# A change to a kernel

A Trainium2 kernel in Tile. Each change is traced through the code before it is run; then its result is given, and at the end why.

## The inputs

The reference program's inputs, by name, type and shape:

~~~text
L0_attn_x: float32 [8, 512, 128]
L0_attn_Wq: float32 [128, 128]
L0_attn_Wk: float32 [128, 128]
L0_attn_Wv: float32 [128, 1024]
L0_attn_Wo: float32 [1024, 128]
L0_ffn_w_gate: float32 [128, 8]
L0_ffn_c_fc: float32 [8, 128, 384]
L0_ffn_c_proj: float32 [8, 192, 128]
L1_attn_Wq: float32 [128, 128]
L1_attn_Wk: float32 [128, 128]
L1_attn_Wv: float32 [128, 128]
L1_attn_Wb: float32 [4, 128]
L1_attn_Wdec: float32 [4, 128]
L1_attn_Wmix: float32 [4, 128]
L1_attn_mix_bias: float32 [4]
L1_attn_wq_conv: float32 [128, 4]
L1_attn_wk_conv: float32 [128, 4]
L1_attn_wv_conv: float32 [128, 4]
L1_attn_onorm_w: float32 [32]
L1_attn_Wo: float32 [128, 128]
L1_ffn_wqkv: float32 [2, 128, 1536]
L1_ffn_q_scale: float32 [2, 64]
L1_ffn_k_scale: float32 [2, 64]
L1_ffn_wo: float32 [2, 512, 128]
L1_ffn_ln_g: float32 [2, 128]
L1_ffn_ln_b: float32 [2, 128]
L1_ffn_w1: float32 [2, 128, 682]
L1_ffn_b1: float32 [2, 682]
L1_ffn_w2: float32 [2, 341, 128]
L1_ffn_b2: float32 [2, 128]
~~~

## The kernel

This version passes the check below. Parts that the changes do not touch are left out, as marked.

~~~python
from contextlib import ExitStack
import numpy as np
import concourse.bass as bass
import concourse.tile as tile
from concourse import mybir
from concourse.masks import make_identity
F32 = mybir.dt.float32
F32R = mybir.dt.float32r
BF16 = mybir.dt.bfloat16
I32 = mybir.dt.int32
AF = mybir.ActivationFunctionType
ALU = mybir.AluOpType
AX = mybir.AxisListType
PSUM = bass.MemoryType.PSUM
DRAM = bass.MemoryType.DRAM
P = 128
B, T, D = 8, 512, 128
N = B * T
NT = N // P
TPB = T // P
NEG = -1.0e30
def bc(ap, axis, n):
    u = ap.unsqueeze(axis)
    shape = list(u.shape)
    shape[axis] = n
    return u.to_broadcast(shape)
def strided(ap, dims):
    return bass.AP(tensor=ap.tensor, offset=ap.offset, ap=[list(ap.ap[0])] + [list(d) for d in dims])
class Consts:
    def __init__(self, nc, pool):
        self.ident = pool.tile([P, P], F32, name="ident")
        make_identity(nc, self.ident)
        self.ones = pool.tile([P, P], F32, name="ones")
        nc.vector.memset(self.ones, 1.0)
def rsqrt(nc, pool, v, tag):
    r = pool.tile(list(v.shape), F32, name=f"rsq_{tag}", tag=f"rsq{len(v.shape)}")
    h = pool.tile(list(v.shape), F32, name=f"rsh_{tag}", tag=f"rsh{len(v.shape)}")
    nc.scalar.activation(r, v, AF.Sqrt)
    nc.vector.reciprocal(r, r)
    nc.vector.tensor_tensor(h, r, r, ALU.mult)
    nc.vector.tensor_tensor(h, h, v, ALU.mult)
    nc.vector.tensor_scalar(h, h, -0.5, 1.5, ALU.mult, ALU.add)
    nc.vector.tensor_tensor(v, r, h, ALU.mult)
def layernorm_tokens(nc, pool, src, dst, tiles, tag):
    n = len(tiles)
    t0 = tiles[0]
    st = pool.tile([P, n, nc.vector.BN_STATS_DIM], F32, name=f"lnst_{tag}", tag="lnst")
    mv = pool.tile([P, n, 2], F32, name=f"lnmv_{tag}", tag="lnmv")
# ... lines 49 to 51 left out
    rs = pool.tile([P, n], F32, name=f"lnrs_{tag}", tag="lnrs")
# ... lines 53 to 56 left out
def moe_route(nc, pool, psum, psum2, cst, xn, xnT, w_gate, tab):
    E, CAP = 8, 512
    wg = pool.tile([P, E], F32, name="wg")
    nc.sync.dma_start(out=wg, in_=w_gate)
    lg_ps = psum.tile([P, NT, E], F32, name="lg_ps", tag="w")
    for t in range(NT):
        nc.tensor.matmul(lg_ps[:, t, :], lhsT=xnT[:, t * P : (t + 1) * P], rhs=wg, start=True, stop=True)
    lg = pool.tile([P, NT, E], F32, name="lg")
    nc.vector.tensor_copy(lg, lg_ps)
    mx = pool.tile([P, NT], F32, name="r_mx")
    nc.vector.tensor_reduce(mx, lg, AX.X, ALU.max)
    p = pool.tile([P, NT, E], F32, name="r_p")
    nc.vector.tensor_tensor(p, lg, bc(mx, 2, E), ALU.subtract)
    nc.scalar.activation(p, p, AF.Exp)
    sm = pool.tile([P, NT], F32, name="r_sm")
    nc.vector.tensor_reduce(sm, p, AX.X, ALU.add)
    nc.vector.reciprocal(sm, sm)
    nc.vector.tensor_tensor(p, p, bc(sm, 2, E), ALU.mult)
    rank = pool.tile([P, NT, E], F32, name="r_rank")
    nc.vector.memset(rank, 0.0)
    tmp = pool.tile([P, NT, E], F32, name="r_tmp")
    key = lg
    nc.vector.tensor_tensor(key, lg, bc(mx, 2, E), ALU.subtract)
    nc.vector.tensor_scalar(tmp, p, float(np.finfo(np.float32).tiny), None, ALU.is_ge)
    nc.vector.tensor_tensor(key, key, tmp, ALU.mult)
# ... lines 82 to 92 left out
    msk = pool.tile([P, NT, E], F32, name="r_msk")
    nc.vector.tensor_scalar(msk, rank, 2.0, None, ALU.is_lt)
    before = pool.tile([P, P], F32, name="before")
# ... lines 96 to 100 left out
    pre_ps = psum.tile([P, NT, E], F32, name="pre_ps", tag="w")
    nc.tensor.matmul(pre_ps.rearrange("p t e -> p (t e)"), lhsT=before, rhs=mskf, start=True, stop=True)
    cnt_ps = psum2.tile([P, NT, E], F32, name="cnt_ps", tag="c")
    nc.tensor.matmul(cnt_ps.rearrange("p t e -> p (t e)"), lhsT=cst.ones, rhs=mskf, start=True, stop=True)
    cnt = pool.tile([P, NT, E], F32, name="r_cnt")
    nc.vector.tensor_copy(cnt, cnt_ps)
    inc = pool.tile([P, NT, E], F32, name="r_inc")
    for e in range(E):
        nc.vector.tensor_tensor_scan(inc[:, :, e], cst.ones[:, 0:NT], cnt[:, :, e], 0.0, ALU.mult, ALU.add)
    pos = pool.tile([P, NT, E], F32, name="r_pos")
# ... lines 111 to 115 left out
    base_i = pool.tile([P, E], I32, name="r_basei")
    nc.gpsimd.iota(base_i, [[CAP, E]], base=0, channel_multiplier=0)
    base = pool.tile([P, E], F32, name="r_base")
# ... lines 119 to 121 left out
    for k in range(2):
        nc.vector.tensor_scalar(msk, rank, float(k), None, ALU.is_equal)
        wk = pool.tile([P, NT], F32, name=f"r_w{k}")
        sl = pool.tile([P, NT], F32, name=f"r_slot{k}")
        vl = pool.tile([P, NT], F32, name=f"r_vl{k}")
# ... lines 127 to 129 left out
        off = pool.tile([P, NT], F32, name=f"r_off{k}")
        nc.vector.tensor_scalar(off, vl, -65536.0, 65536.0, ALU.mult, ALU.add)
        nc.vector.tensor_tensor(off, off, sl, ALU.add)
        si = pool.tile([P, NT], I32, name=f"r_si{k}")
        nc.vector.tensor_copy(si, off)
        nc.vector.tensor_tensor(sl, sl, vl, ALU.mult)
        gi = pool.tile([P, NT], I32, name=f"r_gi{k}")
# ... lines 137 to 149 left out
def moe_experts(nc, pool, psum, cst, tab, tab2, c_fc, c_proj, experts):
    for e in experts:
        cfc = pool.tile([P, 384], F32, name=f"cfc{e}", tag="cfc")
        nc.sync.dma_start(out=cfc, in_=c_fc[e])
        cp0 = pool.tile([P, P], F32, name=f"cp0_{e}", tag="cp0")
        nc.sync.dma_start(out=cp0, in_=c_proj[e, 0:P, :])
        cp1 = pool.tile([64, P], F32, name=f"cp1_{e}", tag="cp1")
        nc.sync.dma_start(out=cp1, in_=c_proj[e, P:192, :])
        rows = slice(e * 512, (e + 1) * 512)
        xe = pool.tile([P, 4, P], F32, name=f"xe{e}", tag="xe")
        nc.sync.dma_start(out=xe, in_=tab[rows, :].rearrange("(t p) d -> p t d", p=P))
        tp = psum.tile([P, 4, P], F32, name=f"xe_ps{e}", tag="w")
        for t in range(4):
            nc.tensor.transpose(tp[:, t, :], xe[:, t, :], cst.ident)
        xeT = pool.tile([P, 512], F32, name=f"xeT{e}", tag="xeT")
        nc.scalar.copy(xeT, tp.rearrange("p t d -> p (t d)"))
        ms = []
        for c0, n in ((0, P), (P, 64)):
            aps = psum.tile([P, 512], F32, name=f"ea{e}_{c0}", tag="w")
            nc.tensor.matmul(aps[:n], lhsT=cfc[:, c0 : c0 + n], rhs=xeT, start=True, stop=True)
            sa = pool.tile([P, 512], F32, name=f"esa{e}_{c0}", tag="esa")
            nc.scalar.activation(sa[:n], aps[:n], AF.Silu)
            gps = psum.tile([P, 512], F32, name=f"eg{e}_{c0}", tag="w")
            nc.tensor.matmul(gps[:n], lhsT=cfc[:, 192 + c0 : 192 + c0 + n], rhs=xeT, start=True, stop=True)
            m = pool.tile([P, 512], F32, name=f"em{e}_{c0}", tag=f"em{c0}")
            nc.vector.tensor_tensor(m[:n], gps[:n], sa[:n], ALU.mult)
            ms.append(m)
        ops = psum.tile([P, 4, P], F32, name=f"eo{e}", tag="w")
# ... lines 178 to 181 left out
        oe = pool.tile([P, 4, P], F32, name=f"oe{e}", tag="xe")
        nc.vector.tensor_copy(oe, ops)
        nc.scalar.dma_start(out=tab2[rows, :].rearrange("(t p) d -> p t d", p=P), in_=oe)
def moe_combine(nc, pool, tab2, wts, gidx, gate, groups):
    for q in groups:
        for t in range(4 * q, 4 * q + 4):
            gs = []
            for k in range(2):
                g = pool.tile([P, P], F32, name=f"g{k}_{t}", tag=f"g{k}")
# ... lines 191 to 203 left out
class Attn0:
    def __init__(self, nc, ctx, tc, cst, wpool, dram, zeros, ones, Wq, Wk, Wv, Wo):
        self.nc, self.cst = nc, cst
        self.wqk = wpool.tile([P, 2, P], F32, name="wqk0")
        nc.sync.dma_start(out=self.wqk[:, 0, :], in_=Wq)
        nc.sync.dma_start(out=self.wqk[:, 1, :], in_=Wk)
        self.wv = wpool.tile([P, 1024], F32, name="wv0")
        self.wo = wpool.tile([P, 8, P], F32, name="wo0")
# ... lines 212 to 218 left out
        self.mask = wpool.tile([P, 512], BF16, name="mask0")
# ... lines 220 to 229 left out
        maskT = wpool.tile([P, P], F32, name="maskT0")
# ... lines 231 to 240 left out
        self.maskT = wpool.tile([P, P], BF16, name="maskT0b")
        nc.vector.tensor_copy(self.maskT, maskT)
        self.identb = wpool.tile([P, P], BF16, name="ident0b")
        nc.vector.tensor_copy(self.identb, cst.ident)
        self.qk_d, self.m_d = [], []
        for n in range(2):
            m_d = dram.tile([2, 8, T], F32, name=f"m_d{n}")
            self.m_d.append(m_d)
            self.qk_d.append([])
            for m in range(2):
                d = dram.tile([P, 4, T], F32, name=f"qk_d{n}_{m}")
                nc.sync.dma_start(out=d[:, 3, :], in_=(zeros, ones)[m])
                self.qk_d[n].append(d)
        self.r_d = [dram.tile([2, 4 * T], F32, name=f"r_d{n}") for n in range(4)]
        self.vp = ctx.enter_context(tc.tile_pool(name="a0v", bufs=2))
        self.qk = ctx.enter_context(tc.tile_pool(name="a0qk", bufs=2))
        self.sk = ctx.enter_context(tc.tile_pool(name="a0sk", bufs=2))
        self.pt = ctx.enter_context(tc.tile_pool(name="a0pt", bufs=2))
        self.cx = ctx.enter_context(tc.tile_pool(name="a0cx", bufs=1))
        self.sm = ctx.enter_context(tc.tile_pool(name="a0sm", bufs=4))
        self.psm = ctx.enter_context(tc.tile_pool(name="a0psm", bufs=2, space=PSUM))
        self.pss = ctx.enter_context(tc.tile_pool(name="a0pss", bufs=3, space=PSUM))
        self.psc = ctx.enter_context(tc.tile_pool(name="a0psc", bufs=2, space=PSUM))
    def values(self, psum, xnT, b, hf):
        nc = self.nc
        vb = self.vp.tile([P, 4, 8, 65], F32, name=f"vb{b}_{hf}", tag="vb")
        nc.gpsimd.memset(vb[:, :, :, 64:65], 1.0)
        for t in range(4):
            ps = psum.tile([P, 512], F32, name=f"v_ps{b}_{t}_{hf}", tag="w")
            nc.tensor.matmul(
                ps,
                lhsT=xnT[:, b * T + t * P : b * T + (t + 1) * P],
                rhs=self.wv[:, hf * 512 : (hf + 1) * 512],
                start=True,
                stop=True,
            )
            nc.scalar.copy(vb[:, t, :, 0:64], ps.rearrange("p (h d) -> p h d", d=64))
        return vb
    def stack(self, psum, xnT, b):
        nc = self.nc
        self.st = []
        for m in range(2):
            hl = self.qk.tile([P, 2, T], F32R, name=f"hl{b}_{m}", tag="hl")
            ps = psum.tile([P, T], F32, name=f"qk_ps{b}_{m}", tag="w")
            nc.tensor.matmul(ps, lhsT=self.wqk[:, m, :], rhs=xnT[:, b * T : (b + 1) * T], start=True, stop=True)
            nc.scalar.copy(hl[:, 0, :], ps)
            nc.vector.tensor_tensor(hl[:, 1, :], ps, hl[:, 0, :], ALU.subtract)
            d = self.qk_d[b % 2][m]
            nc.sync.dma_start(out=d[:, m : m + 2, :], in_=hl.bitcast(F32))
            r = 2 - 2 * m
            nc.sync.dma_start(out=d[:, r, :], in_=hl[:, 0, :].bitcast(F32))
            s = self.sk.tile([P, 4, T], F32R, name=f"{'QK'[m]}S{b}", tag="QK"[m])
            nc.sync.dma_start(
                out=s.bitcast(F32), in_=d.rearrange("p r t -> (p r) t").rearrange("(g p) t -> p g t", p=P)
            )
            self.st.append(s)
        return self.st
    def maxima(self, b, g, st, mxs):
        nc = self.nc
        q, k = st
        for qb in range(4):
            w = (qb + 1) * P
            for i in range(4):
                rows = slice(32 * i, 32 * i + 32)
                s = self.psm.tile([P, 512], F32, name=f"s{b}_{g}_{qb}_{i}", tag="m")
                nc.tensor.matmul(
                    s[:, 0:w], lhsT=q[rows, g, qb * P : (qb + 1) * P], rhs=k[rows, g, 0:w], start=True, stop=True
                )
                jk = self.sm.tile([P, 512], BF16, name=f"jk{b}_{g}_{qb}_{i}", tag="jk", bufs=2)
                h = 4 * (g % 2) + i
                nc.vector.tensor_tensor_reduce(
                    jk[:, 0:w],
                    s[:, 0:w],
                    self.mask[:, 512 - w : 512],
                    1.0,
                    -3.0e38,
                    ALU.add,
                    ALU.max,
                    accum_out=mxs[:, qb, h : h + 1],
                )
    def place_maxima(self, psum, b, hf, st, mxs):
        nc, cst = self.nc, self.cst
        ps = psum.tile([8, T], F32, name=f"m_ps{b}_{hf}", tag="w")
        for qb in range(4):
            nc.tensor.transpose(ps[:, qb * P : (qb + 1) * P], mxs[:, qb, :], cst.ident)
        mh = self.qk.tile([8, 2, T], F32R, name=f"mh{b}_{hf}", tag="hl")
        nc.scalar.activation(mh[:, 0, :], ps, AF.Copy, scale=-1.0)
        nc.vector.scalar_tensor_tensor(mh[:, 1, :], ps, -1.0, mh[:, 0, :], ALU.mult, ALU.subtract)
        d = self.m_d[hf]
        nc.sync.dma_start(out=d.rearrange("s h t -> h s t"), in_=mh.bitcast(F32))
        for k in range(2):
            nc.sync.dma_start(
                out=st[0][4 * k + 3 : P : 32, 2 * hf : 2 * hf + 2].bitcast(F32),
                in_=d[k].rearrange("(g i) t -> i g t", i=4),
            )
    PTC = (0, 512, 1024, 896)
    @staticmethod
    def head(hp, e):
        return 8 * (hp // 4) + hp % 4 + 4 * e
    def probs(self, b, hp, st):
        nc = self.nc
        q, k = st
        pt = self.pt.tile([P, 2, 1280], F32, name=f"pt{b}_{hp}", tag="pt")
        sc = float(8.0**-0.5)
        def block(s, c0, e, j):
            h = self.head(hp, e)
            g, i = h // 4, h % 4
            rows = slice(32 * i, 32 * i + 32)
            w = 512 - j * P
            nc.tensor.matmul(
                s[:, c0 : c0 + w], lhsT=k[rows, g, j * P : (j + 1) * P], rhs=q[rows, g, j * P : T],
                start=True, stop=False,
            )
            nc.tensor.matmul(s[:, c0 : c0 + P], lhsT=self.identb, rhs=self.maskT, start=False, stop=True)
        for e in range(2):
            for n, js in enumerate(((0,), (1, 3))):
                s = self.pss.tile([P, 512], F32, name=f"st{b}_{hp}_{e}_{n}", tag="s")
                for j in js:
                    block(s, self.PTC[j] - 512 * n, e, j)
                nc.scalar.activation(pt[:, e, 512 * n : 512 * n + 512], s, AF.Exp, scale=sc)
        s = self.pss.tile([P, 2, 256], F32, name=f"st{b}_{hp}_2", tag="s")
        for e in range(2):
            block(s.rearrange("p e q -> p (e q)"), 256 * e, e, 2)
        nc.scalar.activation(pt[:, :, 1024:1280], s, AF.Exp, scale=sc)
        return pt
    def weigh(self, b, hp, pt, vb, U):
        nc = self.nc
        for e in range(2):
            h = self.head(hp, e)
            c = self.psc.tile([65, T], F32, name=f"c{b}_{h}", tag="c")
            for j in range(4):
                c0 = self.PTC[j]
                nc.tensor.matmul(
                    c[:, j * P : T],
                    lhsT=vb[:, j, h % 8, :],
                    rhs=pt[:, e, c0 : c0 + T - j * P],
                    start=(j == 0),
                    stop=(j == 3),
                )
            nc.scalar.copy(U[:, 2 * (hp % 2) + e, :], c)
    def normalize(self, b, quad, U):
        nc = self.nc
        d = self.r_d[quad]
        nc.sync.dma_start(out=d[0:1, :].rearrange("o (e t) -> o e t", e=4), in_=U[64:65, :, :])
        rc = self.sm.tile([P, 16], F32, name=f"rc{b}_{quad}", tag="rc")
        nc.sync.dma_start(out=rc, in_=d[0, :].rearrange("(p k) -> p k", p=P))
        nc.vector.reciprocal(rc, rc)
        nc.sync.dma_start(out=d[1, :].rearrange("(p k) -> p k", p=P), in_=rc)
        R = self.cx.tile([64, 4, T], F32, name=f"R{b}_{quad}", tag="R")
        nc.sync.dma_start(out=R, in_=d[1:2, :].rearrange("o (e t) -> o e t", e=4).to_broadcast([64, 4, T]))
        ctxT = self.cx.tile([P, 2, T], F32, name=f"ctxT{b}_{quad}", tag="ctxT", bufs=4)
        for e in range(2):
            for k in range(2):
                nc.gpsimd.tensor_tensor(
                    ctxT[64 * e : 64 * e + 64, k, :], U[0:64, 2 * k + e, :], R[:, 2 * k + e, :], ALU.mult
                )
        return ctxT
    def project(self, psum, b, ctx):
        nc = self.nc
        sps = self.psc.tile([P, 4, P], F32, name=f"so_ps{b}", tag="c")
        for t in range(4):
            for hp in range(8):
                nc.tensor.matmul(
                    sps[:, t, :],
                    lhsT=ctx[hp // 2][:, hp % 2, t * P : (t + 1) * P],
                    rhs=self.wo[:, hp, :],
                    start=(hp == 0),
                    stop=(hp == 7),
                )
        s = self.cx.tile([P, 4, P], F32, name=f"s0_{b}", tag="s0", bufs=4)
        nc.vector.tensor_copy(s, sps)
        return s
    def run(self, psum, xnT, after, extra):
        halves = [(b, hf) for b in range(B) for hf in range(2)]
        steps = [(b, hp) for b in range(B) for hp in range(8)]
        sts, mx, vbs = {}, {}, {}
        def prepare(b, hf, k):
            if k == 0:
                if hf == 0:
                    sts[b] = self.stack(psum, xnT, b)
                mx[b, hf] = self.sm.tile([P, 4, 8], F32, name=f"mxs{b}_{hf}", tag="mxs", bufs=2)
            if k in (1, 2):
                self.maxima(b, 2 * hf + k - 1, sts[b], mx[b, hf])
            if k == 2:
                self.place_maxima(psum, b, hf, sts[b], mx[b, hf])
            if k == 3:
                vbs[b, hf] = self.values(psum, xnT, b, hf)
        for k in range(4):
            prepare(0, 0, k)
        ctx = []
        pt = self.probs(0, 0, sts[0])
        for n, (b, hp) in enumerate(steps):
            cur = pt
            hn = n // 4 + 1
            if n + 1 < len(steps):
                b1, hp1 = steps[n + 1]
                pt = self.probs(b1, hp1, sts[b1])
            if hn < len(halves):
                prepare(*halves[hn], hp % 4)
            if hp % 2 == 0:
                U = self.cx.tile([65, 4, T], F32, name=f"U{b}_{hp}", tag="U", bufs=3)
            self.weigh(b, hp, cur, vbs[b, hp // 4], U)
            if hp % 2 == 1:
                ctx.append(self.normalize(b, hp // 2, U))
            if hp == 7:
                old, ctx = ctx, []
            extra(n)
            if hp == 3 and b > 0:
                after(b - 1, self.project(psum, b - 1, old))
        after(B - 1, self.project(psum, B - 1, old))
def layer0(nc, tc, cst, a, xin, x1, dram):
    with ExitStack() as ctx:
        big = ctx.enter_context(tc.tile_pool(name="l0big", bufs=1))
        psum = ctx.enter_context(tc.tile_pool(name="l0ps", bufs=1, space=PSUM))
        wp = ctx.enter_context(tc.tile_pool(name="l0w", bufs=1))
        rp = ctx.enter_context(tc.tile_pool(name="l0r", bufs=1))
        lp = ctx.enter_context(tc.tile_pool(name="l0ln", bufs=1))
        ep = ctx.enter_context(tc.tile_pool(name="l0e", bufs=1))
        gp = ctx.enter_context(tc.tile_pool(name="l0g", bufs=2))
        xn = big.tile([P, NT, D], F32, name="xn0")
        xnT = big.tile([P, N], F32, name="xnT0")
        zero = ep.tile([P, 4, P], F32, name="zero", tag="xe")
        nc.vector.memset(zero, 0.0)
        ones = ep.tile([P, T], F32, name="one", tag="xeT")
        nc.vector.memset(ones, 1.0)
        tab = dram.tile([4096, D], F32, name="tab")
        tab2 = dram.tile([4096, D], F32, name="tab2")
        for k in range(8):
            nc.gpsimd.dma_start(
                out=tab[k * 512 : (k + 1) * 512, :].rearrange("(p t) d -> p t d", p=P), in_=zero
            )
        for q in range(8):
            nc.sync.dma_start(
                out=xn[:, 4 * q : 4 * q + 4, :], in_=xin[q * T : (q + 1) * T, :].rearrange("(t p) d -> p t d", p=P)
            )
        at = Attn0(
            nc, ctx, tc, cst, wp, dram, zero.rearrange("p t d -> p (t d)"), ones,
            a["L0_attn_Wq"], a["L0_attn_Wk"], a["L0_attn_Wv"], a["L0_attn_Wo"],
        )
        def normalized(q0, q1):
            ts = list(range(4 * q0, 4 * q1))
            layernorm_tokens(nc, lp, xn, xn, ts, f"a{q0}")
            for q in range(q0, q1):
                ps = psum.tile([P, 4, P], F32, name=f"xnT_ps{q}", tag="w")
                for k in range(4):
                    nc.tensor.transpose(ps[:, k, :], xn[:, 4 * q + k, :], cst.ident)
                nc.scalar.copy(xnT[:, q * 512 : (q + 1) * 512], ps.rearrange("p k d -> p (k d)"))
        normalized(0, 1)
        gate = xn
        held = []
        moe = {}
        def extra(n):
            if n == 0:
                normalized(1, 8)
                moe["r"] = moe_route(nc, rp, psum, at.psc, cst, xn, xnT, a["L0_ffn_w_gate"], tab)
            elif 24 <= n < 32:
                moe_experts(nc, ep, psum, cst, tab, tab2, a["L0_ffn_c_fc"], a["L0_ffn_c_proj"], [n - 24])
            elif 32 <= n < 36:
                moe_combine(nc, gp, tab2, *moe["r"], gate, [2 * n - 64, 2 * n - 63])
        def after(b, s):
            held.append((b, s))
            if b < 3:
                return
            for b, s in held:
                xr = gp.tile([P, 4, D], F32, name=f"xr{b}", tag="xr", bufs=1)
                rows = slice(b * T, (b + 1) * T)
                nc.sync.dma_start(out=xr, in_=xin[rows, :].rearrange("(t p) d -> p t d", p=P))
                nc.gpsimd.tensor_tensor(s, s, gate[:, 4 * b : 4 * b + 4, :], ALU.mult)
                nc.gpsimd.tensor_tensor(xr, xr, s, ALU.add)
                nc.sync.dma_start(out=x1[rows, :].rearrange("(t p) d -> p t d", p=P), in_=xr)
            held.clear()
        at.run(psum, xnT, after, extra)
class Delta:
    def __init__(self, nc, wp, psum, cst, a):
        self.nc, self.cst = nc, cst
        self.w = wp.tile([P, 4, 392], F32, name="d_w")
        small = wp.tile([8, P], F32, name="d_small")
        nc.sync.dma_start(out=small[0:4, :], in_=a["L1_attn_Wb"])
        nc.sync.dma_start(out=small[4:8, :], in_=a["L1_attn_Wmix"])
        ps = psum.tile([P, 4, P], F32, name="dw_ps", tag="w")
        nc.tensor.transpose(ps[:, 0, 0:8], small, cst.ident[0:8, 0:8])
        nc.vector.tensor_copy(self.w[:, 3, 384:392], ps[:, 0, 0:8])
        wdec = wp.tile([4, P], F32, name="d_wdec")
        nc.sync.dma_start(out=wdec, in_=a["L1_attn_Wdec"])
        ps = psum.tile([P, 4, P], F32, name="dd_ps", tag="w")
        nc.tensor.transpose(ps[:, 0, 0:4], wdec, cst.ident[0:4, 0:4])
        self.wdec = wp.tile([P, 4, 32], F32, name="d_wdecT")
        nc.vector.tensor_copy(self.wdec, bc(ps[:, 0, 0:4], 2, 32))
        self.mixb = wp.tile([1, 4], F32, name="d_mixb")
        nc.sync.dma_start(out=self.mixb, in_=a["L1_attn_mix_bias"])
        for k, nm in enumerate("qkv"):
            nat = wp.tile([P, P], F32, name=f"d_nat{nm}", tag="d_nat", bufs=2)
            nc.sync.dma_start(out=nat, in_=a[f"L1_attn_W{nm}"])
            cw = wp.tile([P, 4], F32, name=f"d_cw{nm}", tag="d_cw", bufs=2)
            nc.sync.dma_start(out=cw, in_=a[f"L1_attn_w{nm}_conv"])
            ps = psum.tile([P, 4, P], F32, name=f"dw_ps{nm}", tag="w")
            for j in range(4):
                sc = wp.tile([P, P], F32, name=f"d_sc{nm}{j}", tag="d_sc", bufs=2)
                nc.vector.tensor_scalar(sc, nat, cw[:, j : j + 1], None, ALU.mult)
                nc.tensor.transpose(ps[:, j, :], sc, cst.ident)
            nc.vector.tensor_copy(self.w[:, :, k * P : (k + 1) * P], ps)
        nat = wp.tile([P, P], F32, name="d_nato", tag="d_nat", bufs=2)
        nc.sync.dma_start(out=nat, in_=a["L1_attn_Wo"])
        on = wp.tile([P, 1], F32, name="d_on")
        for h in range(4):
            nc.sync.dma_start(out=on[32 * h : 32 * h + 32, :], in_=a["L1_attn_onorm_w"])
        ps = psum.tile([P, 4, P], F32, name="dwo_ps", tag="w")
        nc.tensor.transpose(ps[:, 0, :], nat, cst.ident)
        self.wo = wp.tile([P, P], F32, name="d_wo")
        nc.vector.tensor_scalar(self.wo, ps[:, 0, :], on, None, ALU.mult)
        self.strict = wp.tile([P, 32], F32, name="d_strict")
        self.incl = wp.tile([P, 32], F32, name="d_incl")
        self.block = wp.tile([P, P], F32, name="d_block")
        nc.gpsimd.memset(self.strict, -1.0)
        nc.gpsimd.memset(self.incl, 1.0)
        nc.gpsimd.memset(self.block, 0.0)
        for c in range(4):
            q = slice(32 * c, 32 * c + 32)
            nc.gpsimd.affine_select(
                out=self.strict[q, :], in_=self.strict[q, :], compare_op=ALU.is_gt, fill=0.0, base=0,
                pattern=[[-1, 32]], channel_multiplier=1,
            )
            nc.gpsimd.affine_select(
                out=self.incl[q, :], in_=self.incl[q, :], compare_op=ALU.is_ge, fill=0.0, base=0,
                pattern=[[1, 32]], channel_multiplier=-1,
            )
            nc.gpsimd.memset(self.block[q, q], 1.0)
        self.zero = wp.tile([1, 512], F32, name="d_zero")
        nc.vector.memset(self.zero, 0.0)
    def group(self, tc, xp, g, s1T):
        nc, cst = self.nc, self.cst
        with ExitStack() as ctx:
            gp = ctx.enter_context(tc.tile_pool(name=f"dg{g}", bufs=1))
            self.gp = gp
            with ExitStack() as c1:
                self._prepare(tc, c1, xp, g)
            with ExitStack() as c2:
                self._scan(tc, c2, g, s1T)
    def _prepare(self, tc, ctx, xp, g):
        nc, cst, gp = self.nc, self.cst, self.gp
        sp = ctx.enter_context(tc.tile_pool(name=f"ds{g}", bufs=2))
        psum = ctx.enter_context(tc.tile_pool(name=f"dp{g}", bufs=3, space=PSUM))
        psa = ctx.enter_context(tc.tile_pool(name=f"dpa{g}", bufs=4, space=PSUM))
        qkv = gp.tile([P, 16, 384], F32, name=f"d_qkv{g}")
        bm = gp.tile([P, 16, 8], F32, name=f"d_bm{g}")
        ema = gp.tile([P, 4, 4, P], F32, name=f"d_ema{g}")
        vb = gp.tile([P, 4, 4, P], F32, name=f"d_vb{g}")
        qT = gp.tile([P, 4, T], F32, name=f"d_qT{g}")
        kT = gp.tile([P, 4, T], F32, name=f"d_kT{g}")
        kbT = gp.tile([P, 4, T], F32, name=f"d_kbT{g}")
        A2T = gp.tile([P, 64, 32], F32, name=f"d_A2T{g}")
        ss = sp.tile([P, 16, 8], F32, name=f"d_ss{g}", bufs=1)
        for bl in range(4):
            b = 4 * g + bl
            for t in range(4):
                bt = 4 * bl + t
                pr = psum.tile([P, 392], F32, name=f"d_pr{b}_{t}", tag="w")
                for j in (3, 0, 1, 2):
                    n = 392 if j == 3 else 384
                    nc.tensor.matmul(
                        pr[:, 0:n],
                        lhsT=xp[:, b, j + t * P : j + (t + 1) * P],
                        rhs=self.w[:, j, 0:n],
                        start=(j == 3),
                        stop=False,
                    )
                nc.tensor.matmul(pr[:, 388:392], lhsT=cst.ones[0:1, :], rhs=self.mixb, start=False, stop=True)
                sg = sp.tile([P, 384], F32, name=f"d_sg{b}_{t}", tag="sg")
                nc.scalar.activation(sg, pr[:, 0:384], AF.Sigmoid)
                nc.scalar.activation(bm[:, bt, :], pr[:, 384:392], AF.Sigmoid)
                nc.vector.tensor_tensor(qkv[:, bt, :], pr[:, 0:384], sg, ALU.mult)
            four = slice(4 * bl, 4 * bl + 4)
            sq = sp.tile([P, 4, 256], F32, name=f"d_sq{b}", tag="sq")
            nc.scalar.activation(sq, qkv[:, four, 0:256], AF.Square)
            nc.vector.tensor_reduce(
                ss[:, four, :], sq.rearrange("p t (h d) -> p t h d", d=32), AX.X, ALU.add
            )
            gps = psum.tile([P, T], F32, name=f"d_gps{b}", tag="w")
            nc.tensor.matmul(
                gps, lhsT=self.wdec.rearrange("p h r -> p (h r)"), rhs=xp[:, b, 3 : 3 + T], start=True, stop=True
            )
            gam = sp.tile([P, T], F32, name=f"d_gam{b}", tag="gam")
            nc.scalar.activation(gam, gps, AF.Sigmoid)
            vps = psum.tile([P, T], F32, name=f"d_vps{b}", tag="w")
            for t in range(4):
                nc.tensor.transpose(vps[:, t * P : (t + 1) * P], qkv[:, 4 * bl + t, 256:384], cst.ident)
            vg = sp.tile([P, T], F32, name=f"d_vg{b}", tag="vg")
            nc.vector.scalar_tensor_tensor(vg, gam, 1.0, vps, ALU.subtract, ALU.mult)
            em = sp.tile([P, T], F32, name=f"d_em{b}", tag="em")
            nc.vector.tensor_tensor_scan(em, gam, vg, 0.0, ALU.mult, ALU.subtract)
            eps = psum.tile([P, 4, P], F32, name=f"d_eps{b}", tag="w")
# ... lines 632 to 642 left out
        for bl in range(4):
# ... lines 644 to 647 left out
            kb = sp.tile([P, 4, P], F32, name=f"d_kb{b}", tag="kb")
# ... lines 649 to 654 left out
            for dst, src in ((qT, qkv[:, four, 0:P]), (kT, qkv[:, four, P:256]), (kbT, kb)):
                ps = psum.tile([P, 4, P], F32, name=f"d_tps{b}", tag="w")
# ... lines 657 to 659 left out
        A = gp.tile([P, 64, 32], F32, name=f"d_A{g}", tag="TT")
        for dst, lt, rt, mask in ((A, kbT, kT, self.strict), (A2T, kT, qT, self.incl)):
            banks = [psa.tile([P, 16, 32], F32, name=f"d_aps{g}_{h}", tag="a") for h in range(4)]
# ... lines 663 to 677 left out
        Ap = sp.tile([P, 2, 32, 32], F32, name=f"d_Ap{g}", bufs=1)
        Tp = sp.tile([P, 2, 32, 32], F32, name=f"d_Tp{g}", bufs=1)
# ... lines 680 to 684 left out
        for i in range(1, 32):
            for s in range(2):
                pr = sp.tile([P, 1024], F32, name=f"d_fs{g}_{i}_{s}", tag="sq")
# ... lines 688 to 692 left out
        TT = gp.tile([P, 64, 32], F32, name=f"d_TT{g}", tag="TT")
# ... lines 694 to 697 left out
    def _scan(self, tc, ctx, g, s1T):
# ... lines 699 to 704 left out
        sp = ctx.enter_context(tc.tile_pool(name=f"dz{g}", bufs=2))
        ps1 = ctx.enter_context(tc.tile_pool(name=f"dz1{g}", bufs=1, space=PSUM))
        ps2 = ctx.enter_context(tc.tile_pool(name=f"dz2{g}", bufs=2, space=PSUM))
        S_ps = ps1.tile([P, 4, P], F32, name=f"d_S{g}")
# ... lines 709 to 716 left out
        S = sp.tile([P, 4, P], F32, name=f"d_Sb{g}", tag="S")
        nc.vector.memset(S, 0.0)
        o_all = sp.tile([P, 4, 4, P], F32, name=f"d_o{g}", bufs=1)
        ms = sp.tile([P, 4, 16], F32, name=f"d_ms{g}", bufs=1)
        for t in range(4):
            O = ps2.tile([P, 4, P], F32, name=f"d_O{g}_{t}", tag="O")
            for c in range(4):
                r = slice(32 * c, 32 * c + 32)
                cols = slice(t * P + 32 * c, t * P + 32 * c + 32)
                R_ps = ps2.tile([P, 4, P], F32, name=f"d_R{g}_{t}_{c}", tag="R")
                for b in range(4):
                    nc.tensor.matmul(R_ps[r, b, :], lhsT=kbT[:, b, cols], rhs=S[:, b, :], start=True, stop=True)
                R = sp.tile([P, 4, P], F32, name=f"d_Rs{g}_{t}_{c}", tag="Rs")
                nc.vector.tensor_tensor(R[r], vb[r, :, t, :], R_ps[r], ALU.subtract)
                U_ps = ps1.tile([P, 4, P], F32, name=f"d_U{g}_{t}_{c}", tag="U")
# ... lines 732 to 737 left out
                U = sp.tile([P, 4, P], F32, name=f"d_Us{g}_{t}_{c}", tag="Us")
# ... lines 739 to 755 left out
                S = sp.tile([P, 4, P], F32, name=f"d_Sb{g}_{t}_{c}", tag="S")
                nc.vector.tensor_tensor(S, S_ps, bc(self.block, 1, 4), ALU.mult)
            dl = sp.tile([P, 4, P], F32, name=f"d_dl{g}_{t}", tag="dl")
# ... lines 759 to 762 left out
            sq = sp.tile([P, 4, P], F32, name=f"d_osq{g}_{t}", tag="osq")
# ... lines 764 to 771 left out
        for b in range(4):
            ps = ps2.tile([P, T], F32, name=f"d_oT{g}_{b}", tag="R")
            for t in range(4):
                nc.tensor.transpose(ps[:, t * P : (t + 1) * P], o_all[:, t, b, :], cst.ident)
            oT = sp.tile([P, T], F32, name=f"d_oTs{g}_{b}", tag="oT")
            nc.scalar.copy(oT, ps)
            wps = ps2.tile([P, T], F32, name=f"d_wo{g}_{b}", tag="O")
            nc.tensor.matmul(wps, lhsT=self.wo, rhs=oT, start=True, stop=True)
            nc.vector.tensor_copy(s1T[:, 4 * g + b, :], wps)
def transpose_normalized(nc, tc, cst, x1, xp):
    with ExitStack() as ctx:
        lp = ctx.enter_context(tc.tile_pool(name="t1", bufs=2))
        psum = ctx.enter_context(tc.tile_pool(name="t1ps", bufs=4, space=PSUM))
        nc.gpsimd.memset(xp[:, :, 0:3], 0.0)
        for b in range(B):
            x = lp.tile([P, 4, D], F32, name=f"x1_{b}", tag="x1")
            nc.sync.dma_start(out=x, in_=x1[b * T : (b + 1) * T, :].rearrange("(t p) d -> p t d", p=P))
            xn = lp.tile([P, 4, D], F32, name=f"xn1_{b}", tag="xn")
            layernorm_tokens(nc, lp, x, xn, list(range(4)), f"b{b}")
            ps = psum.tile([P, 4, P], F32, name=f"xp_ps{b}", tag="w")
# ... lines 792 to 794 left out
def layer1_attention(nc, tc, cst, a, xp, s1T):
    with ExitStack() as ctx:
        wp = ctx.enter_context(tc.tile_pool(name="dw", bufs=1))
        with tc.tile_pool(name="dwps", bufs=4, space=PSUM) as psum:
            dl = Delta(nc, wp, psum, cst, a)
        for g in range(2):
            dl.group(tc, xp, g, s1T)
HID = 341
HCH = ((0, P), (P, P), (2 * P, HID - 2 * P))
def rotary_tables():
    half = np.arange(0, 64, 2, dtype=np.float32)
    inv = np.float32(1.0) / np.float32(10000.0) ** (half / np.float32(64))
    t = np.arange(T, dtype=np.float32)
    fr = t[:, None] * inv[None, :]
    fr = np.concatenate([fr, fr], axis=-1).astype(np.float64)
    scale = ((half.astype(np.float64) + 25.6) / 89.6)[None, :] ** ((t - T // 2) / 32.0)[:, None].astype(np.float64)
    scale = np.concatenate([scale, scale], axis=-1)
    cos = np.cos(fr)
    sin = np.sin(fr)
    sin[:, :32] *= -1.0
    return np.stack([cos * scale, sin * scale, cos / scale, sin / scale]).astype(np.float32)
class Ffn:
    def __init__(self, nc, ctx, tc, cst, a):
        self.nc, self.cst, self.a = nc, cst, a
        self.cp = ctx.enter_context(tc.tile_pool(name="fc", bufs=1))
        self.wp = ctx.enter_context(tc.tile_pool(name="fw", bufs=1))
        self.bp = ctx.enter_context(tc.tile_pool(name="fb", bufs=2))
        self.sp = ctx.enter_context(tc.tile_pool(name="fs", bufs=2))
        self.tp = ctx.enter_context(tc.tile_pool(name="ft", bufs=4))
        self.psum = ctx.enter_context(tc.tile_pool(name="fps", bufs=2, space=PSUM))
        self.pss = ctx.enter_context(tc.tile_pool(name="fpss", bufs=3, space=PSUM))
        self.psp = ctx.enter_context(tc.tile_pool(name="fpsp", bufs=2, space=PSUM))
        self.pso = ctx.enter_context(tc.tile_pool(name="fpso", bufs=1, space=PSUM))
        self.rot = self.cp.tile([P, 4, 4, 64], F32, name="f_rot")
        nc.sync.dma_start(out=self.rot, in_=a["rotary"].rearrange("k (t p) d -> p k t d", p=P))
        self.band = self.cp.tile([P, 192], F32, name="f_band")
# ... lines 831 to 839 left out
        self.mean = self.cp.tile([P, P], F32, name="f_mean")
        nc.vector.memset(self.mean, 1.0 / D)
    def weights(self, l):
        nc, a, wp, cst = self.nc, self.a, self.wp, self.cst
        self.wqkv = wp.tile([P, 1536], F32, name=f"f_wqkv{l}", tag="wqkv")
        nc.sync.dma_start(out=self.wqkv, in_=a["L1_ffn_wqkv"][l])
        self.wo = wp.tile([P, 4, P], F32, name=f"f_wo{l}", tag="wo")
        nc.scalar.dma_start(out=self.wo, in_=a["L1_ffn_wo"][l].rearrange("(c p) d -> p c d", p=P))
        self.w1 = wp.tile([P, 2 * HID], F32, name=f"f_w1{l}", tag="w1")
        nc.sync.dma_start(out=self.w1, in_=a["L1_ffn_w1"][l])
        self.w2 = wp.tile([P, 3, P], F32, name=f"f_w2{l}", tag="w2")
        self.b1 = wp.tile([P, 6], F32, name=f"f_b1{l}", tag="b1")
# ... lines 852 to 858 left out
        cols = wp.tile([P, 3], F32, name=f"f_cols{l}", tag="cols")
# ... lines 860 to 862 left out
        for hf in range(2):
            for k, (c0, n) in enumerate(HCH):
                c1 = hf * HID + c0
                col = slice(3 * hf + k, 3 * hf + k + 1)
                ps = self.psum.tile([P, 1], F32, name=f"f_b1ps{l}_{hf}_{k}", tag="w")
                nc.tensor.matmul(ps[0:n, :], lhsT=self.w1[:, c1 : c1 + n], rhs=lb, start=True, stop=True)
                nc.vector.tensor_tensor(self.b1[0:n, col], self.b1[0:n, col], ps[0:n, :], ALU.add)
        qk = wp.tile([1, P], F32, name=f"f_qk{l}", tag="qk")
        nc.sync.dma_start(out=qk[:, 0:64], in_=a["L1_ffn_q_scale"][l])
        nc.sync.dma_start(out=qk[:, 64:128], in_=a["L1_ffn_k_scale"][l])
        ps = self.psum.tile([P, P], F32, name=f"f_qkps{l}", tag="w")
        nc.tensor.matmul(ps, lhsT=cst.ones[0:1, :], rhs=qk, start=True, stop=True)
        self.tab = wp.tile([P, 4, 4, 64], F32, name=f"f_tab{l}", tag="tab")
# ... lines 876 to 886 left out
    def add_residual(self, y, b, ps, bias=None):
        nc = self.nc
        for rows, c in ((slice(0, 64), 0), (slice(64, 128), 1)):
            d = y[rows, b, c : c + T]
            if bias is None:
                nc.vector.tensor_tensor(d, ps[rows, :], d, ALU.add)
            else:
                nc.vector.scalar_tensor_tensor(d, ps[rows, :], bias[rows, :], d, ALU.add, ALU.add)
    def attention(self, y, l):
        self.proj = {}
        self._project(y, l, 0)
        steps = [(b, t) for b in range(B) for t in range(4)]
        pend = self._scores(l, *steps[0])
        for k, (b, t) in enumerate(steps):
            if t == 1 and b + 1 < B:
                self._project(y, l, b + 1)
            cur = pend
            if k + 1 < len(steps):
                pend = self._scores(l, *steps[k + 1])
            self._values(y, l, b, t, cur)
    def _project(self, y, l, b):
        nc, cst = self.nc, self.cst
        u = f"{l}_{b}"
        q = self.bp.tile([P, 4, 512], F32, name=f"f_q{u}", tag="q")
        k = self.bp.tile([P, 4, 512], F32, name=f"f_k{u}", tag="k")
        v = self.bp.tile([P, 4, 512], F32, name=f"f_v{u}", tag="v")
        ss = self.bp.tile([P, 2, 4, 8], F32, name=f"f_ss{u}", tag="ss")
        for t in range(4):
            h = y[:, b, t * P : (t + 1) * P]
            for m, dst in enumerate((q, k)):
                ps = self.psum.tile([P, 512], F32, name=f"f_p{u}_{t}_{m}", tag="w")
                nc.tensor.matmul(ps, lhsT=h, rhs=self.wqkv[:, 512 * m : 512 * m + 512], start=True, stop=True)
                sq = self.sp.tile([P, 512], F32, name=f"f_sq{u}_{t}_{m}", tag="sq")
# ... lines 920 to 922 left out
                rc = self.sp.tile([P, 8, 64], F32, name=f"f_rc{u}_{t}_{m}", tag="rc")
                rs = self.sp.tile([P, 8, 64], F32, name=f"f_rs{u}_{t}_{m}", tag="rs")
# ... lines 925 to 934 left out
            ps = self.psum.tile([P, 512], F32, name=f"f_pv{u}_{t}", tag="w")
# ... lines 936 to 939 left out
        rq = self.bp.tile([P, 4, 8], F32, name=f"f_rq{u}", tag="rq")
        nc.vector.tensor_scalar(rq, ss[:, 0], 8.0, None, ALU.mult)
        qT = self.bp.tile([P, 4, T], F32, name=f"f_qT{u}", tag="qT")
        kT = self.bp.tile([P, 4, T], F32, name=f"f_kT{u}", tag="kT")
        for t in range(4):
            k4 = k[:, t, :].rearrange("p (h d) -> p h d", d=64)
            nc.gpsimd.tensor_tensor(k4, k4, bc(ss[:, 1, t, :], 2, 64), ALU.mult)
            for src, dst in ((q, qT), (k, kT)):
                ps = self.psum.tile([P, 4, P], F32, name=f"f_tp{u}_{t}", tag="w")
# ... lines 949 to 952 left out
    def _scores(self, l, b, t):
        nc = self.nc
        u = f"{l}_{b}"
        _, rq, qT, kT = self.proj[b]
        c0 = 64 if t == 0 else 0
        keys = slice(t * P - 64 + c0, (t + 1) * P)
        mx = self.tp.tile([P, 8], F32, name=f"f_mx{u}_{t}", tag="mx")
        sm = self.tp.tile([P, 8], F32, name=f"f_sm{u}_{t}", tag="sm")
        pr = self.sp.tile([P, 8, 192], F32, name=f"f_pr{u}_{t}", tag="pr")
        for pp in range(2):
            for s in range(2):
                sps = self.pss.tile([P, 2, 192], F32, name=f"f_s{u}_{t}_{pp}_{s}", tag="s")
# ... lines 965 to 974 left out
                for k2 in range(2):
                    hd = 2 * (2 * pp + k2) + s
                    nc.vector.tensor_tensor_reduce(
# ... lines 978 to 983 left out
                        ALU.max,
                        accum_out=mx[:, hd : hd + 1],
                    )
        nb = self.tp.tile([P, 8], F32, name=f"f_nb{u}_{t}", tag="nb")
        nc.vector.scalar_tensor_tensor(nb, mx, -1.0, rq[:, t, :], ALU.mult, ALU.mult)
        for hd in range(8):
            nc.scalar.activation(
# ... lines 991 to 994 left out
                bias=nb[:, hd : hd + 1],
                accum_out=sm[:, hd : hd + 1],
            )
        return pr, sm
    def _values(self, y, l, b, t, scored):
        nc, cst = self.nc, self.cst
        u = f"{l}_{b}"
        v = self.proj[b][0]
        pr, sm = scored
        if t == 0:
            self.oT = self.bp.tile([P, 4, T], F32, name=f"f_oT{u}", tag="oT", bufs=1)
        oT = self.oT
        nc.vector.reciprocal(sm, sm)
        ops = self.pso.tile([P, 8, 64], F32, name=f"f_o{u}_{t}", tag="o")
        for hf in range(2):
            own = self.psp.tile([P, 4, P], F32, name=f"f_own{u}_{t}_{hf}", tag="p")
            for i in range(4):
                nc.tensor.transpose(own[:, i, :], pr[:, 4 * hf + i, 64:192], cst.ident)
            pt = self.sp.tile([P, 4, P], F32, name=f"f_pt{u}_{t}_{hf}", tag="pt")
            nc.vector.tensor_copy(pt, own)
            if t > 0:
                prev = self.psp.tile([P, 4, P], F32, name=f"f_prev{u}_{t}_{hf}", tag="p")
                for i in range(4):
                    nc.tensor.transpose(prev[0:64, i, :], pr[:, 4 * hf + i, 0:64], cst.ident)
                pv = self.sp.tile([P, 4, P], F32, name=f"f_pp{u}_{t}_{hf}", tag="pp")
# ... lines 1020 to 1028 left out
        o = self.sp.tile([P, 8, 64], F32, name=f"f_os{u}_{t}", tag="os")
        nc.vector.tensor_tensor(o, ops, bc(sm, 2, 64), ALU.mult)
        ps = self.psum.tile([P, 4, P], F32, name=f"f_otp{u}_{t}", tag="w")
        of = o.rearrange("p h d -> p (h d)")
# ... lines 1033 to 1035 left out
        if t == 3:
            ps = self.psum.tile([P, T], F32, name=f"f_wops{u}", tag="w")
# ... lines 1038 to 1040 left out
    def feed_forward(self, y, l):
        nc, cst = self.nc, self.cst
        vps = self.pso.tile([P, NT], F32, name=f"f_var{l}", tag="o")
        halves = [self.bp.tile([P, 4, T], F32, name=f"f_hc{l}_{k}", tag="q") for k in range(2)]
        hcs = [halves[b // 4][:, b % 4, :] for b in range(B)]
        for b in range(B):
            h = y[:, b, 0:T]
            mps = self.psum.tile([P, T], F32, name=f"f_mps{l}_{b}", tag="w")
            nc.tensor.matmul(mps, lhsT=self.mean, rhs=h, start=True, stop=True)
            nc.vector.tensor_tensor(hcs[b], h, mps, ALU.subtract)
            sq = self.sp.tile([P, T], F32, name=f"f_hsq{l}_{b}", tag="sq")
# ... lines 1052 to 1057 left out
        rs = self.tp.tile([P, NT], F32, name=f"f_rstd{l}", tag="rstd", bufs=1)
        nc.vector.tensor_scalar(rs, vps, 1e-5, None, ALU.add)
        rsqrt(nc, self.tp, rs, f"fv{l}")
        for b in range(B):
            rps = self.psum.tile([P, T], F32, name=f"f_rps{l}_{b}", tag="w")
# ... lines 1063 to 1071 left out
            hn = self.sp.tile([P, T], F32, name=f"f_hn{l}_{b}", tag="os")
            nc.vector.scalar_tensor_tensor(hn, hcs[b], self.lg, rps, ALU.mult, ALU.mult)
            ms = []
            for k, (c0, n) in enumerate(HCH):
                gps = self.pss.tile([P, T], F32, name=f"f_g{l}_{b}_{k}", tag="s")
                nc.tensor.matmul(gps[0:n], lhsT=self.w1[:, HID + c0 : HID + c0 + n], rhs=hn, start=True, stop=True)
                gl = self.sp.tile([P, T], F32, name=f"f_gl{l}_{b}_{k}", tag="pp")
                nc.scalar.activation(gl[0:n], gps[0:n], AF.Gelu, bias=self.b1[0:n, 3 + k : 4 + k])
                aps = self.psp.tile([P, T], F32, name=f"f_a{l}_{b}_{k}", tag="p")
                nc.tensor.matmul(aps[0:n], lhsT=self.w1[:, c0 : c0 + n], rhs=hn, start=True, stop=True)
                m = self.sp.tile([P, T], F32, name=f"f_m{l}_{b}_{k}", tag=("rc", "rs", "pt")[k])
                nc.vector.scalar_tensor_tensor(
# ... lines 1084 to 1086 left out
            ps = self.psum.tile([P, T], F32, name=f"f_w2ps{l}_{b}", tag="w")
# ... lines 1088 to 1090 left out
def skew(nc, xp, y):
    nc.gpsimd.memset(y[64:128, :, 0:1], 0.0)
    nc.gpsimd.memset(y[0:64, :, T : T + 1], 0.0)
    for b in range(B):
        nc.vector.tensor_copy(y[0:64, b, 0:T], xp[0:64, b, 3 : 3 + T])
        nc.scalar.copy(y[64:128, b, 1 : T + 1], xp[64:128, b, 3 : 3 + T])
def layer1_ffn(nc, tc, cst, a, y):
    with ExitStack() as ctx:
        f = Ffn(nc, ctx, tc, cst, a)
        for l in range(2):
            f.weights(l)
            f.attention(y, l)
            f.feed_forward(y, l)
def finish(nc, tc, cst, x1, y, s1T, out):
    with ExitStack() as ctx:
        pool = ctx.enter_context(tc.tile_pool(name="fin", bufs=3))
        psum = ctx.enter_context(tc.tile_pool(name="finps", bufs=4, space=PSUM))
        for b in range(B):
            g = pool.tile([P, T + 1], F32, name=f"fin_g{b}", tag="g")
# ... lines 1110 to 1112 left out
            ps = psum.tile([P, 4, P], F32, name=f"fin_ps{b}", tag="w")
            for t in range(4):
                nc.tensor.transpose(ps[:, t, :], s1T[:, b, t * P : (t + 1) * P], cst.ident)
            o = pool.tile([P, 4, P], F32, name=f"fin_o{b}", tag="o")
# ... lines 1117 to 1119 left out
def network(tc, out, a):
    nc = tc.nc
    with ExitStack() as ctx:
        cp = ctx.enter_context(tc.tile_pool(name="const", bufs=1))
        dram = ctx.enter_context(tc.tile_pool(name="dram", bufs=1, space=DRAM))
        xin = a["L0_attn_x"].rearrange("b t d -> (b t) d")
        x1 = dram.tile([N, D], F32, name="x1")
        cst = Consts(nc, cp)
        layer0(nc, tc, cst, a, xin, x1, dram)
        yp = ctx.enter_context(tc.tile_pool(name="resid", bufs=1))
        y = yp.tile([P, B, T + 1], F32, name="y")
        s1T = yp.tile([P, B, T], F32, name="s1T")
        with tc.tile_pool(name="xp", bufs=1) as xpp:
            xp = xpp.tile([P, B, T + 3], F32, name="xp")
# ... lines 1134 to 1138 left out
_INS = [
# ... lines 1140 to 1170 left out
_COLUMNS = {
# ... lines 1172 to 1180 left out
def kernel(**inputs):
# ... lines 1182 to 1184 left out
    data = {}
    for name in _INS:
        v = np.ascontiguousarray(inputs[name])
        data[name] = v.reshape(_COLUMNS[name]) if name in _COLUMNS else v
    data["rotary"] = rotary_tables()
    arrays, aps = {}, {}
    for name, v in data.items():
        arrays[f"in_{name}_dram"] = v
        aps[name] = nc.dram_tensor(f"in_{name}_dram", v.shape, mybir.dt.from_np(v.dtype), kind="ExternalInput").ap()
    out = nc.dram_tensor("out_0_dram", (B, T, D), F32, kind="ExternalOutput").ap()
# ... lines 1195 to 1199 left out
~~~

## The check

Each version is built for the chip and then run in the instruction-level simulator with its race detector on. The run must end, and the outputs must be finite and agree with the reference within bounds. A version can fail by a data race, a semaphore race, a deadlock, NaN or inf, wrong values, a read of memory that it has not written, or a refusal by the build. The simulator fills memory that was never written with NaN and refuses most reads of bytes that still belong to an earlier tile. Tile gives a tile its slot at its first write; tiles of one tag take their slots in the order in which the code first writes them, while other ready work may be reordered; a deadlock over slots is found when the kernel is built. The race detector takes semaphore waits and drains, with what follows from them, as order. Queue order serves between TensorE's matmuls and transposes, except in the row-tile case below; on another engine it does not order a compute instruction's write after an earlier compute instruction's read, whatever the distance. It also counts as data races, when nothing orders them, two engines on one PSUM bank and 32-partition quadrant, reads included; two matmuls from different row tiles of one tiling mode into one bank and quadrant; and two Pool instructions in which different Q7 cores both read or both write the same 16 partitions, the cores being counted from each operand's start partition. A wait on an engine's compute instruction covers its earlier compute instructions. Most reads of SBUF or PSUM bytes last written under another tensor's name are refused, padding included.

## Change 1, to the kernel above

~~~diff
--- before.py
+++ after.py
@@ -411,32 +411,44 @@
         nc.vector.tensor_copy(s, sps)
         return s
     def run(self, psum, xnT, after, extra):
-        halves = [(b, hf) for b in range(B) for hf in range(2)]
         steps = [(b, hp) for b in range(B) for hp in range(8)]
         sts, mx, vbs = {}, {}, {}
-        def prepare(b, hf, k):
-            if k == 0:
-                if hf == 0:
-                    sts[b] = self.stack(psum, xnT, b)
-                mx[b, hf] = self.sm.tile([P, 4, 8], F32, name=f"mxs{b}_{hf}", tag="mxs", bufs=2)
-            if k in (1, 2):
-                self.maxima(b, 2 * hf + k - 1, sts[b], mx[b, hf])
-            if k == 2:
-                self.place_maxima(psum, b, hf, sts[b], mx[b, hf])
-            if k == 3:
-                vbs[b, hf] = self.values(psum, xnT, b, hf)
-        for k in range(4):
-            prepare(0, 0, k)
+        def stack(b):
+            sts[b] = self.stack(psum, xnT, b)
+        def maxima(b, g):
+            hf = g // 2
+            if g % 2 == 0:
+                mx[hf] = self.sm.tile([P, 4, 8], F32, name=f"mxs{b}_{hf}", tag="mxs", bufs=2)
+            self.maxima(b, g, sts[b], mx[hf])
+            if g % 2 == 1:
+                self.place_maxima(psum, b, hf, sts[b], mx[hf])
+        def values(b, hf):
+            vbs[b, hf] = self.values(psum, xnT, b, hf)
+        stack(0)
+        for g in range(2):
+            maxima(0, g)
+        values(0, 0)
         ctx = []
         pt = self.probs(0, 0, sts[0])
+        for g in range(2, 4):
+            maxima(0, g)
+        extra(-1)
         for n, (b, hp) in enumerate(steps):
             cur = pt
-            hn = n // 4 + 1
             if n + 1 < len(steps):
                 b1, hp1 = steps[n + 1]
                 pt = self.probs(b1, hp1, sts[b1])
-            if hn < len(halves):
-                prepare(*halves[hn], hp % 4)
+            if hp == 1:
+                values(b, 1)
+            if hp == 0 and b > 0:
+                maxima(b, 3)
+            if b + 1 < B:
+                if hp == 0:
+                    stack(b + 1)
+                if hp in (2, 4, 6):
+                    maxima(b + 1, hp // 2 - 1)
+                if hp == 5:
+                    values(b + 1, 0)
             if hp % 2 == 0:
                 U = self.cx.tile([65, 4, T], F32, name=f"U{b}_{hp}", tag="U", bufs=3)
             self.weigh(b, hp, cur, vbs[b, hp // 4], U)
@@ -490,7 +502,7 @@
         held = []
         moe = {}
         def extra(n):
-            if n == 0:
+            if n == -1:
                 normalized(1, 8)
                 moe["r"] = moe_route(nc, rp, psum, at.psc, cst, xn, xnT, a["L0_ffn_w_gate"], tab)
             elif 24 <= n < 32:
~~~

### Trace

1. The diff, hunk by hunk.
- Hunk 1, helpers: `prepare` becomes `stack(b)`, `maxima(b, g)` and `values(b, hf)`. `mx` is now keyed by `hf` alone. Tags touched: "mxs" (bufs=2), "jk" (bufs=2), "hl", "Q", "K" (bufs=2), "vb" (bufs=2), PSUM "w" (bufs=1) and "m"; DRAM `qk_d[b % 2]`, `m_d[hf]`.
- Hunk 1, prologue: adds `maxima(0, 2)`, `maxima(0, 3)` and `extra(-1)` after `probs(0, 0, ...)`.
- Hunk 1, loop: `values(b, 1)` at hp 1, `maxima(b, 3)` at hp 0 for b > 0, `stack(b + 1)` at hp 0, `maxima(b + 1, 0..2)` at hp 2, 4, 6, `values(b + 1, 0)` at hp 5.
- Hunk 2: `normalized(1, 8)` and `moe_route` move from n == 0 to n == -1.

2. Is `xnT` written before `stack(b + 1)` reads it? `stack(1)` now comes at n = 0 and reads `xnT[:, 512:1024]`. `extra(-1)` precedes the loop, and `normalized(1, 8)` writes `xnT[:, q * 512 : (q + 1) * 512]` for q = 1..7. The prologue's `stack(0)` and `values(0, 0)` read columns 0:512, written by `normalized(0, 1)`. `extra(0)` now matches no branch, so the routing runs once, and `moe["r"]` is set well before n = 32.

3. Are the maxima placed in Q before `probs` needs them? `head(hp, e) = 8 * (hp // 4) + hp % 4 + 4 * e`, so hp 0..3 read groups g = 0, 1 and hp 4..7 read g = 2, 3. `place_maxima` writes `st[0][4 * k + 3 : P : 32, 2 * hf : 2 * hf + 2]`.
- b = 0: hf 0 is placed before `probs(0, 0)`. hf 1 is placed in the prologue, and `probs(0, 4)` comes at n = 3.
- b = 1: g = 0 at n = 2, g = 1 with placement at n = 4, and `probs(1, 0)` at n = 7. g = 2 at n = 6, g = 3 with placement at n = 8, and `probs(1, 4)` at n = 11.
- b = 7: g = 0, 1, 2 at n = 50, 52, 54, g = 3 at n = 56, and `probs(7, 4)` at n = 59.
Every head sees its placed rows in program order.

4. Do the maxima see unplaced rows? `maxima(b, g)` reads `q[rows, g, ...]`, including rows 3 and 7 of each 32. Those hold zeros from `d[:, 3, :]` until placement. g = 0, 1 are read before the hf 0 placement, and g = 2, 3 before the hf 1 placement. The hf 0 placement touches only groups 0:2, so g = 2 at n = 6 still reads zeros there.

5. Does `mx[hf]` name the right tile? `mx[1]` is allocated at `maxima(b + 1, 2)` (n = 6) and used again at `maxima(b, 3)` with b = 1 (n = 8). Nothing assigns `mx[1]` between. `mx[0]` is allocated at n = 2 and finished at n = 4. Columns: `h = 4 * (g % 2) + i` gives 0..3 for even g and 4..7 for odd g, for qb = 0..3. All 4 × 8 columns are written before `nc.tensor.transpose(..., mxs[:, qb, :], ...)`. Slot order: mxs0_0, mxs0_1, mxs1_0 (n = 2), mxs1_1 (n = 6 to 8), mxs2_0 (n = 10). mxs2_0 needs mxs1_0 released, which happened at n = 4. At most one tile is live in program order.

6. Can tags "Q" and "K" deadlock with the earlier `stack`? QS(b+1) needs the slot of QS(b-1). At n = 8, `stack(2)` needs QS0 and KS0 free. Their last reader is `probs(0, 7)`, issued at n = 6, and their last maxima access is in the prologue. At n = 48, `stack(7)` needs QS5, last read at n = 46. QS1 is live at n = 8 alongside QS2: two tiles in two slots. The release depends only on earlier-traced work.

7. Tag "vb", two slots. The write order is vb0_0 (prologue), vb0_1 (n = 1), vb1_0 (n = 5), vb1_1 (n = 9), vb2_0 (n = 13).
- vb1_0 needs vb0_0, last read by `weigh` at hp 3 (n = 3).
- vb1_1 needs vb0_1, last read at n = 7.
- vb7_1 at n = 57 needs vb6_1, done at n = 55.
`weigh` reads `vbs[b, hp // 4]`: vb0_1 first at n = 4, vb1_0 first at n = 8, both after their writes. `values` writes columns 0:64 for t = 0..3 and the memset writes column 64, so the tile is whole.

8. Tag "hl", shared by `hl` and `mh`. At n = 8 the order is mh1_1, hl2_0, hl2_1. Each tile is read only by instructions inside the call that writes it: the subtract, then the DMAs to `d`. hl2_1 waits on the DMA out of mh1_1, traced earlier, so there is no cycle. PSUM "w" in the bufs=1 pool behaves alike: `m_ps`, `qk_ps` and `v_ps` are each drained by the lines right after their matmuls or transposes.

9. PSUM tag "c" in `moe_route`. `cnt_ps` comes from `at.psc` and is read by `nc.vector.tensor_copy(cnt, cnt_ps)` at once. At n = -1 it is the first tile of the tag, before any `c` of `weigh`, so it takes a free bank. The bank count stays 1 + 2 + 3 + 2 = 8, since no tag or shape changes. Several lines of `moe_route` and `layernorm_tokens` are left out, and their calls keep the same arguments.

10. DRAM reuse: is a rewrite ordered after the earlier read? `qk_d[0]` is written by `stack(0)`, read into `s`, and rewritten by `stack(2)` at n = 8. `m_d[0]` is rewritten at n = 4, 12, and so on, and `m_d[1]`, first written in the prologue, at n = 8, 16. The Trainium skill, in "DMA: Bandwidth & Descriptors", states that a shared queue does not order two DMAs, so the queue is no argument. These are tiles from `dram.tile(...)`, and Tile derives read-after-write and write-after-read waits from each tile's access history. The read and the rewrite both go through the same tile object, so the rewrite carries a wait on the reading DMA.

11. Placement into a Q tile that TensorE is reading. At n = 8, `probs(1, 1)` reads groups 0, 1 of QS1, then the DMA writes groups 2:4 of rows 3 and 7 (mod 32). The byte ranges are disjoint. The DMA follows the reads of `maxima(1, 2)` and `maxima(1, 3)` as a tracked write-after-read on `st[0]`. The row-tiled matmuls of `maxima` each get their own `s` tile of tag "m", and those of `probs` are unchanged within each call.

12. The held `pt` across the prologue. pt0_0 is live while `extra(-1)` runs, and pt0_1 takes the second slot at n = 0. pt0_2 at n = 1 needs pt0_0, read by `weigh` at n = 0. Nothing in the prologue uses tag "pt". `old`, `project` and `after` keep their positions.

13. Weighing. No read comes ahead of its write, no tag holds more live tiles than slots, and every slot release depends on earlier-traced instructions. The riskiest new access is `stack(1)` reading `xnT[:, 512:1024]` at n = 0, closed by `extra(-1)` before the loop together with `if n == -1`. Next comes `mx[1]` carried from n = 6 to n = 8, closed because only `g % 2 == 0` reallocates it. The remaining risk lies in a scheduling-order deadlock at build or in the omitted lines. The forecast is a pass.

Verdict before the run: it passes the check (chance of passing: 88 in 100).

### Result

The version passed the check.

## Why change 1 passed

A near version read memory that it had not written, or went out of bounds:

~~~text
RuntimeError: Attempt to read data for sbuf tensor xnT0_90 (id: 9) accessed memory that's uninitialized
~~~

From that version to this one:

~~~diff
--- before.py
+++ after.py
@@ -433,4 +433,5 @@
         for g in range(2, 4):
             maxima(0, g)
+        extra(-1)
         for n, (b, hp) in enumerate(steps):
             cur = pt
@@ -502,5 +503,5 @@
         moe = {}
         def extra(n):
-            if n == 0:
+            if n == -1:
                 normalized(1, 8)
                 moe["r"] = moe_route(nc, rp, psum, at.psc, cst, xn, xnT, a["L0_ffn_w_gate"], tab)
~~~

The change moves `stack(b + 1)` to `hp == 0`, so `stack(1)` is traced at n = 0, ahead of `extra(n)`, which stands near the end of the loop body. Its matmul reads `rhs=xnT[:, b * T : (b + 1) * T]`, columns 512:1024 for b = 1. Before the loop `normalized(0, 1)` has written columns 0:512 alone; the rest comes from `nc.scalar.copy(xnT[:, q * 512 : (q + 1) * 512], ...)` inside `normalized(1, 8)`.

The deciding rule comes from the code: that copy has to be traced before the first read, because Tile orders a read after the writes traced ahead of it. `extra(-1)` before the loop, together with `if n == -1`, keeps this order.

The near version lacks both lines. Its `normalized(1, 8)` is traced in `extra(0)`, after `stack(1)`, and the message reports an uninitialized read of `xnT0_90`. The message names no instruction; in the printed code the only reads of `xnT` beyond column 512 traced before `extra(0)` are the matmuls into `qk_ps` in `stack(1)`.

The original kernel also had `if n == 0`. There `hn = n // 4 + 1` reached `(1, 0)` at n = 4, so `stack(1)` came four steps after `extra(0)`. A run on a chip: not run.

The trace in hindsight. Step 2 decided it: it placed `stack(1)` at n = 0, its read at columns 512:1024, and closed that read with `extra(-1)` and `if n == -1`, the two lines the near version lacks. Step 13 was false in saying that no tag holds more live tiles than slots and that every release depends on earlier-traced instructions. Tag "ctxT" has `bufs=4`, the four tiles in `old` are read by `project` only at the end of n = 11, and `ctxT1_0` (n = 9) and `ctxT1_1` (n = 11) are traced before that, so their slots wait on later-traced matmuls. The change leaves this order as it was, and the build found no deadlock. Step 12's "Nothing in the prologue uses tag "pt"" holds only for the added calls, since `probs(0, 0, ...)` writes `pt0_0` there. Step 9 rested on left-out lines of `moe_route` and `layernorm_tokens`, and said so. Step 10 rested on Tile's dependency tracking of the DRAM tiles `qk_d` and `m_d`, which no printed kernel line shows. The pass settles the build-time deadlock doubt of step 13 and shows no race in the simulator for steps 10 and 11; on a chip these are not run.

To carry over. When a change moves a pipeline's prefetch to an earlier loop step, find the line that writes each slice it reads, callbacks such as `extra(n)` included, and check that the write is traced before the read within that same step.
